# A change to a kernel

A Trainium2 kernel in raw Bass. Each change is traced through the code before it is run; then its result is given, and at the end why.

## The inputs

From the reference program:

~~~python
kernel_name = 'mk_decoder_postln_d1_seqx_r8_e1b203'
~~~

The reference program's inputs, by name, type and shape:

~~~text
x: float32 [1, 1024, 128]
ctx_1024: float32 [1, 6404, 128]
mask_SxS2_ik0: int32 [1024, 6404]
L0_attn_Wq: float32 [128, 128]
L0_attn_bq: float32 [128]
L0_attn_Wk: float32 [128, 8]
L0_attn_bk: float32 [8]
L0_attn_Wv: float32 [128, 8]
L0_attn_bv: float32 [8]
L0_attn_Wo: float32 [128, 128]
L0_attn_bo: float32 [128]
L0_xattn_Wq: float32 [128, 128]
L0_xattn_bq: float32 [128]
L0_xattn_Wk: float32 [128, 128]
L0_xattn_bk: float32 [128]
L0_xattn_Wv: float32 [128, 128]
L0_xattn_bv: float32 [128]
L0_xattn_Wo: float32 [128, 128]
L0_xattn_bo: float32 [128]
L0_ffn_router_w: float32 [8, 128]
L0_ffn_router_b: float32 [8]
L0_ffn_expert_w: float32 [8, 128, 128]
L0_ffn_expert_b: float32 [8, 128]
~~~

## The kernel

This version passes the check below. Parts that the changes do not touch are left out, as marked.

~~~python
from contextlib import ExitStack
from functools import partial
import concourse.bass as bass
from concourse import mybir
F32 = mybir.dt.float32
BF16 = mybir.dt.bfloat16
I32 = mybir.dt.int32
U8 = mybir.dt.uint8
ALU = mybir.AluOpType
ACT = mybir.ActivationFunctionType
AX = mybir.AxisListType
ds = bass.ds
P = 128
D = 128
Q = 1024
QT = Q // P
HEADS = 16
DH = D // HEADS
GH = 2
NG = HEADS // GH
KEYS = 6404
PAIR = 256
NP = -(-KEYS // PAIR)
KPAD = NP * PAIR
FRONT = KPAD - KEYS
NB = KPAD // P
SELF_PAIRS = Q // PAIR
MIN_PAIRS = 3
SPLIT = 3
SROWS = SPLIT * SPLIT * DH
PEN = SROWS
MAXROW = SROWS + 1
KR = MAXROW + SPLIT
CH = GH * PAIR // P
NBANK = GH * QT * PAIR // 512
E = 8
EPS = 1e-5
SCALE = float(DH) ** -0.5
PENALTY = -(2.0 ** 100)
VW = DH + 1
def decoder_layer(nc, t, out):
    ctx = ExitStack()
    with ctx:
        def sb(name, shape, dt=F32):
            return ctx.enter_context(nc.sbuf_tensor(name, shape, dt))
        def ps(name, shape):
            return ctx.enter_context(nc.psum_tensor(name, shape, F32))
        def sem(name):
            return ctx.enter_context(nc.semaphore(name))
        def dram(name, shape, dt):
            return nc.dram_tensor(name, shape, dt, kind="Internal").ap()
# ... lines 52 to 54 left out
        wq_x, wk_x, wv_x, wo_x = (sb(n, [P, D]) for n in ("wq_x", "wk_x", "wv_x", "wo_x"))
        wk_s, wv_s = sb("wk_s", [P, DH]), sb("wv_s", [P, DH])
        bq_s, bq_x, bk_x = sb("bq_s", [P, 1]), sb("bq_x", [P, 1]), sb("bk_x", [P, 1])
# ... lines 58 to 60 left out
        bo = sb("bo", [P, D])
        ident = sb("ident", [P, P])
        penI = sb("penI", [P, P], BF16)
        ones = sb("ones", [P, P], BF16)
        zrow = sb("zrow", [P, 512], BF16)
        Qs = sb("Qs", [P, HEADS, Q], BF16)
        Kself = sb("Kself", [P, Q], BF16)
        Kx = sb("Kx", [P, 3, GH, KPAD], BF16)
        prob = sb("prob", [P, CH, Q])
        Vs = sb("Vs", [P, Q // P, VW])
        Vx = sb("Vx", [P, NB, HEADS, VW])
        vst = sb("vst", [P, 2, GH, VW])
        real = sb("real", [P, NB])
        ctxs = sb("ctxs", [P, PAIR])
        kf = sb("kf", [P, PAIR])
        kr = sb("kr", [P, PAIR])
        vf = sb("vf", [P, 2, D])
        kp = sb("kp", [P, SPLIT, PAIR], BF16)
        gint = sb("gint", [P, QT, PAIR], I32)
        grow = sb("grow", [P, QT, PAIR], BF16)
        gcol = sb("gcol", [P, QT, PAIR], BF16)
        mx = sb("mx", [P, 2, GH * QT])
        mxt = sb("mxt", [P, GH * QT])
# ... lines 84 to 88 left out
        attn = sb("attn", [P, QT, D])
        cnt = sb("cnt", [P, NB])
        lp = sb("lp", [P, 2 * NB], BF16)
        sm = sb("sm", [P, 2, NP])
        down = sb("down", [P, NP])
        steer = sb("steer", [1, 4], I32)
        sc1 = sb("sc1", [P, 8])
        penr = sb("penr", [NB, P], BF16)
# ... lines 97 to 115 left out
        acc = Kx[:, 2, 1, :]
# ... lines 117 to 122 left out
        ST = [ps(f"ST{n}", [P, Q]) for n in range(2)]
        SR_BANK = (0, 1, 2, 0, 1, 2, 0, 1)
        SR_BACK = (2, 2, 4, 3, 3, 3, 3, 3)
        SR = [ps(f"SR{n}", [P, 512]) for n in range(2)]
        O = ps("O", [P, 512])
        M = ps("M", [P, 512])
        SR.append(M)
        sems = {n_: sem(n_) for n_ in (
            "in_x in_r bo_added in_w cst0 cst q_out k_out k_in krow s_k_ready s_k_ev s_k_parts s_v_ready vs_ones vs_made "
            "mask_in0 mask_in1 mask_used mask_added mask_counts counted flags flag_sums steered pen_made "
            "ctx_in x_k_ready x_k_ev x_k_parts kd_out x_v_ready vf_made vx_made kx_in0 kx_in1 kx_in2 "
            "v_staged grow_in grow_ready grow_free gcol_in gcol_ready gcol_free dve_chain "
            "passed we_in logits shifted router_exp coef coefT coefT_copied y_all y_bias f_sum f_res f_stats f_var f_std "
            "out_done stored").split()}
        for a_ in "sx":
            for n_ in ("q_ready q_parts q_in0 q_in row_ready row_free mx mx_turned mx_copied mx_chain mx_parts "
                       "max_in0 max_in1 col_ready exp pv o_copied o_turned rden normed aT aT_copied y res "
                       "stats var std x xT xT_copied").split():
                sems[f"{a_}_{n_}"] = sem(f"{a_}_{n_}")
        def S(name):
            return sems[name]
        block = ctx.enter_context(nc.Block())
        def kstack(a, g, rows, hh, start, size):
            if a == "s":
                return Kself[0:rows, ds(start, size)]
            return Kx[0:rows, g % 3, hh, ds(start, size)]
        def loop(eng, start, end):
            if isinstance(end, int):
                yield from range(start, end)
            else:
                with eng.Fori(start, end) as i:
                    yield i
        def at(eng, value):
            return value if isinstance(value, int) else eng.snap(value)
        def wait_count(eng, semaphore, value):
            eng.wait_ge(semaphore, value)
            eng.sem_inc(S("passed"), 1)
        def pe_attention(pe, a, n, n1, general):
            rows_r = SROWS if a == "s" else SROWS + 1
            def row_bank(g, U, i, j):
                pe.wait_ge(S(a + "_row_free"), U * NBANK + (j + 3 - SR_BACK[j]))
                hh = j // (NBANK // GH)
                for r in range(2):
                    qt = 2 * (j % (NBANK // GH)) + r
                    o = SR[SR_BANK[j]][:, r * PAIR:(r + 1) * PAIR]
                    mm = nc.tensor.matmul(o, Qs[0:rows_r, GH * g + hh, qt * P:(qt + 1) * P],
                                          kstack(a, g, rows_r, hh, i * PAIR, PAIR),
                                          start=True, stop=not general, skip_group_check=True)
                    if general:
                        mm = nc.tensor.matmul(o, penI[:, :], grow[:, qt, :], start=False, stop=True,
                                              skip_group_check=True)
                mm.then_inc(S(a + "_row_ready"), 1)
            def row_begin(U):
                if general:
                    pe.wait_ge(S("grow_ready"), U + 1)
            def row_end():
                if general:
                    pe.drain().then_inc(S("grow_free"), 1)
# ... lines 181 to 199 left out
            def values(T, i, b, back=0):
                pe.wait_ge(S(a + "_exp"), T * CH + (GH * b + GH + 2 - CH * back))
                if a == "x":
                    pe.wait_ge(S("v_staged"), T * 2 + (b + 1 - 2 * back))
                for hh in range(GH):
                    for half in range(2):
                        r = 32 * (2 * hh + half)
                        v = Vs[:, 2 * i + b, :] if a == "s" else vst[:, b, hh, :]
                        mm = nc.tensor.matmul(O[r:r + VW, :], v,
                                              prob[:, GH * b + hh, half * 512:(half + 1) * 512],
                                              start=False, stop=False, skip_group_check=True)
                mm.then_inc(S(a + "_pv"), 1)
            def clear_o(g):
                if g:
                    pe.wait_ge(S(a + "_o_copied"), g)
                nc.tensor.matmul(O[:, :], zrow[:, 0:P], zrow[:, :], start=True, stop=False,
                                 skip_group_check=True)
            def max_turn(g):
                pe.wait_ge(S(a + "_mx"), n1 * (g + 1))
                if g:
                    pe.wait_ge(S(a + "_mx_copied"), g)
                if g >= 2:
                    pe.wait_ge(S(a + "_normed"), g - 1)
                nc.tensor.transpose(M[0:GH * QT, 0:P], mx[:, g % 2, :], ident[:, :]) \
                    .then_inc(S(a + "_mx_turned"), 1)
            def o_turn(g):
                pe.wait_ge(S(a + "_o_copied"), g + 1)
                pe.wait_ge(S(a + "_mx_copied"), min(g + 2, NG))
                if g:
                    pe.wait_ge(S(a + "_normed"), g)
                for t_ in range(4):
                    mm = nc.tensor.transpose(M[:, t_ * P:(t_ + 1) * P], osb[:, t_ * P:(t_ + 1) * P],
                                             ident[:, :])
                mm.then_inc(S(a + "_o_turned"), 1)
            def loaded(g):
                if g == 1:
                    pe.wait_ge(S(a + "_q_in"), 16 * 9)
                if a == "x":
                    pe.wait_ge(S(f"kx_in{g % 3}"), n * (4 * 16 * (g // 3 + 1)))
# ... lines 239 to 256 left out
            def step(g, T, i, rg, ri, first=False, last=False):
                U = at(pe, T + n + 1) if rg < NG else None
                def rows(j):
                    if rg < NG:
                        row_bank(rg, U, ri, j)
                def before():
                    if not (first and g == 0):
                        values(T, (i - 1) % n if a == "s" else None, 1, back=1)
                if rg < NG:
                    row_begin(U)
                rows(0)
                if first:
                    rows(1), before(), rows(2)
                    pe.wait_ge(S(f"{a}_max_in{g % 2}"), 16 * SPLIT * (g // 2 + 1))
                    column(g, T, i, 0), rows(3), column(g, T, i, 1)
                else:
                    column(g, T, i, 0), rows(1)
                    if last and g + 1 < NG:
                        max_turn(g + 1)
                    before()
                    if last and g + 1 < NG:
                        pe.wait_ge(S(a + "_mx_copied"), g + 2)
                    elif g:
                        pe.wait_ge(S(a + "_normed"), g)
                    rows(2), column(g, T, i, 1), rows(3)
                rows(4), column(g, T, i, 2), rows(5)
                if first:
                    clear_o(g)
                values(T, i, 0), rows(6), column(g, T, i, 3), rows(7)
                if rg < NG:
                    row_end()
                if first and g:
                    if rg < NG:
                        pe.wait_ge(S(a + "_row_free"), U * NBANK + NBANK)
                    o_turn(g - 1)
            for g in range(NG):
                T0 = at(pe, n * g)
                step(g, T0, 0, g + 1, 1, first=True)
                for i in loop(pe, 1, n1):
                    step(g, at(pe, T0 + i), i, g + 1, i + 1)
                if g + 2 < NG:
                    loaded(g + 2)
                step(g, at(pe, T0 + n1), n1, g + 2, 0, last=True)
            values(at(pe, n * NG), n1 if a == "s" else None, 1, back=1)
            o_turn(NG - 1)
        def act_attention(act, a, n):
            def step(T):
                for c in range(CH):
                    act.wait_ge(S(a + "_col_ready"), T * CH + (c + 1))
                    if c % GH == 0:
                        act.wait_ge(S(a + "_pv"), T * 2 + (c // GH + 1))
                    nc.scalar.activation(prob[:, c, :], ST[c % 2][:, :], ACT.Exp).then_inc(S(a + "_exp"), 1)
            def copy_o(g):
                act.wait_ge(S(a + "_pv"), n * (2 * (g + 1)) + 2)
                if g:
                    act.wait_ge(S(a + "_o_turned"), g)
                nc.scalar.copy(osb[:, :], O[:, :]).then_inc(S(a + "_o_copied"), 1)
            for g in range(NG):
                T0 = at(act, n * g)
                if g:
                    copy_o(g - 1)
                step(T0)
                with act.Fori(1, n) as i:
                    step(at(act, T0 + i))
            copy_o(NG - 1)
        def dve_attention(dve, a, n, n1):
            parts = [0]
            def row_max(g, U, j, first):
                dve.wait_ge(S(a + "_row_ready"), U * NBANK + (j + 1))
                o = mx[:, g % 2, 2 * j:2 * j + 2] if first else mxt[:, 2 * j:2 * j + 2]
                nc.vector.tensor_reduce(o, SR[SR_BANK[j]][:, :].rearrange("p (r k) -> p r k", r=2), AX.X,
                                        ALU.max).then_inc(S(a + "_row_free"), 1)
            def row_later(g, U, updates):
                for j in range(NBANK):
                    row_max(g, U, j, False)
                dve.wait_ge(S(a + "_row_free"), U * NBANK + (NBANK + 2))
                nc.vector.tensor_tensor(mx[:, g % 2, :], mx[:, g % 2, :], mxt[:, :], ALU.max) \
                    .then_inc(S(a + "_mx"), 1)
                (dve.wait_ge if a == "s" else partial(wait_count, dve))(S(a + "_mx"), updates)
            def split_max(g):
                def chain(ins):
                    parts[0] += 1
                    ins.then_inc(S(a + "_mx_chain"), 1)
                    dve.wait_ge(S(a + "_mx_chain"), parts[0])
                dve.wait_ge(S(a + "_mx_turned"), g + 1)
                if g:
                    dve.wait_ge(S(f"{a}_max_in{(g - 1) % 2}"), 16 * SPLIT * ((g - 1) // 2 + 1))
                nc.vector.tensor_scalar(negm[:, :], M[0:GH * QT, 0:P], -1.0, None, ALU.mult) \
                    .then_inc(S(a + "_mx_copied"), 1)
                dve.wait_ge(S(a + "_mx_copied"), g + 1)
                chain(nc.vector.tensor_copy(mxp[:, 0, :], negm[:, :]))
                chain(nc.vector.tensor_tensor(negr[:, :], negm[:, :], mxp[:, 0, :], ALU.subtract))
                chain(nc.vector.tensor_copy(mxp[:, 1, :], negr[:, :]))
                chain(nc.vector.tensor_tensor(negm[:, :], negr[:, :], mxp[:, 1, :], ALU.subtract))
                nc.vector.tensor_copy(mxp[:, 2, :], negm[:, :]).then_inc(S(a + "_mx_parts"), 1)
                dve.wait_ge(S(a + "_mx_parts"), g + 1)
            def normalise(g):
                dve.wait_ge(S(a + "_o_turned"), g + 1)
                o = M[:, :].rearrange("p (t h f r) -> p t h f r", t=4, h=GH, f=2)
                nc.vector.reciprocal(rden[:, :, :], M[:, :].rearrange("p (t s r) -> p t s r", t=4, s=4)
                                     [:, :, :, DH]).then_inc(S(a + "_rden"), 1)
                dve.wait_ge(S(a + "_rden"), g + 1)
                rd = rden[:, :, :].rearrange("p t (h f) -> p t h f", h=GH)
                for hh in range(GH):
                    for half in range(2):
                        h0 = (GH * g + hh) * DH
                        ins = nc.vector.tensor_tensor(
                            attn[:, 4 * half:4 * half + 4, h0:h0 + DH], o[:, :, hh, half, 0:DH],
                            rd[:, :, hh, half].unsqueeze(2).to_broadcast([P, 4, DH]), ALU.mult)
                ins.then_inc(S(a + "_normed"), 1)
# ... lines 367 to 375 left out
            for g in range(NG):
                T0 = at(dve, n * g)
                done = at(dve, n1 * (g + 1))
                if g + 1 < NG:
                    row_later(g + 1, at(dve, T0 + n + 1), done + 1)
                if g:
                    normalise(g - 1)
                if g + 1 < NG:
                    for i in loop(dve, 1, n1):
                        row_later(g + 1, at(dve, T0 + n + 1 + i), done + 1 + i)
                    U = at(dve, T0 + n + n)
                    for j in range(NBANK):
                        if g + 2 < NG:
                            row_max(g + 2, U, j, True)
                        if j == 1:
                            split_max(g + 1)
            normalise(NG - 1)
        def sp_max_rows(sp, a, g):
            sp.wait_ge(S(a + "_mx_parts"), g + 1)
            for k in range(SPLIT):
                sp.dma_start(Qs[MAXROW + k:MAXROW + k + 1, GH * g:GH * (g + 1), :]
                             .rearrange("o h (t f) -> o (h t) f", f=P),
                             mxp[:, k, :]).then_inc(S(f"{a}_max_in{g % 2}"), 16)
        def split3(e, src, rest, parts, chain):
            chain(e.tensor_copy(parts[0], src))
            chain(e.tensor_tensor(rest, src, parts[0], ALU.subtract))
            chain(e.tensor_copy(parts[1], rest))
            chain(e.tensor_tensor(src, rest, parts[1], ALU.subtract))
            chain(e.tensor_copy(parts[2], src))
        def chainer(eng, name):
            n_ = [0]
            def chain(ins):
                n_[0] += 1
                ins.then_inc(S(name), 1)
                eng.wait_ge(S(name), n_[0])
            return chain
        @block.sync
        def _(sp):
            def load(dst, src, name):
                sp.dma_start(dst, src).then_inc(S(name), 16)
# ... lines 416 to 420 left out
            for h in range(2):
                load(Kself[PEN:PEN + 1, h * 512:(h + 1) * 512], zrow[0:1, :], "krow")
            def stack_q(a, beside=None):
                base = {"s": 0, "x": 1}[a]
                for k in range(SPLIT):
                    sp.wait_ge(S(a + "_q_parts"), 2 * k + 1)
                    load(qd[k], qp[:, k, :], "q_out")
                if beside:
                    beside()
                sp.wait_ge(S("q_out"), 48 * (base + 1))
                for name, h0, h1 in (("_q_in0", 0, GH), ("_q_in", GH, HEADS)):
                    for k in range(SPLIT):
                        for b in range(SPLIT):
                            r = (k * SPLIT + b) * DH
                            load(Qs[r:r + DH, h0:h1, :],
                                 qd[k].rearrange("(h d) q -> d h q", d=DH)[:, h0:h1, :], a + name)
                    if name == "_q_in0" and a == "s":
                        sp.wait_ge(S("k_out"), 48)
                        for k in range(SPLIT):
                            load(Kself[k * SPLIT * DH:(k + 1) * SPLIT * DH, :], ksd[:, :], "k_in")
            def k_out():
                sp.wait_ge(S("s_k_parts"), 5)
                for b in range(SPLIT):
                    load(ksd[b * DH:(b + 1) * DH, :], kp8[b], "k_out")
# ... lines 445 to 454 left out
            for k in range(SPLIT):
                load(tail[1 + k, :].rearrange("(a b) -> a b", a=NB), ones[0:NB, :], "krow")
            sp.wait_ge(S("bo_added"), 1)
            load(bo[:, :], t["bo_x"].rearrange("(o f) -> o f", o=1).to_broadcast([P, D]), "in_w")
            for g in range(NG):
                sp_max_rows(sp, "s", g)
            sp.wait_ge(S("steered"), 1)
            p0 = sp.snap(sp.value_load(steer[0:1, 0:1], min_val=0, max_val=NP - MIN_PAIRS))
            n = sp.snap(sp.value_load(steer[0:1, 1:2], min_val=MIN_PAIRS, max_val=NP))
            sp.wait_ge(S("pen_made"), 1)
            load(tail[0, :].rearrange("(a b) -> a b", a=NB), penr[:, :], "krow")
            n1 = sp.snap(sp.value_load(steer[0:1, 3:4], min_val=MIN_PAIRS - 1, max_val=NP - 1))
            def k_parts_out(i):
                wait_count(sp, S("x_k_parts"), i * 5 + 5)
                for b in range(SPLIT):
                    sp.dma_start(kd[:, b * DH:(b + 1) * DH, ds(i * PAIR, PAIR)], kp[:, b, :]) \
                        .then_inc(S("kd_out"), 16)
            sp.dma_start(ctxs[:, :], t["ctxT"][:, ds(p0 * PAIR, PAIR)]).then_inc(S("ctx_in"), 16)
            with sp.Fori(0, n1) as i:
                p = sp.snap(nc.s_assert_within(p0 + i + 1, 0, NP - 1))
                wait_count(sp, S("x_v_ready"), i + 1)
                sp.dma_start(ctxs[:, :], t["ctxT"][:, ds(p * PAIR, PAIR)]).then_inc(S("ctx_in"), 16)
                k_parts_out(i)
            k_parts_out(n1)
            wait_count(sp, S("kd_out"), n * 48)
            sp.wait_ge(S("krow"), 16 * (3 + SPLIT + 1))
            def load_k(g):
                if g >= 3:
                    wait_count(sp, S("x_pv"), n * (2 * (g - 2)) + 2)
                with sp.Fori(0, n) as i:
                    p = sp.snap(nc.s_assert_within(p0 + i, 0, NP - 1))
                    for k in range(SPLIT):
                        sp.dma_start(Kx[k * SPLIT * DH:(k + 1) * SPLIT * DH, g % 3, :, ds(i * PAIR, PAIR)],
                                     kd[GH * g:GH * (g + 1), :, ds(i * PAIR, PAIR)].rearrange("h r k -> r h k")) \
                            .then_inc(S(f"kx_in{g % 3}"), 16)
                    sp.dma_start(Kx[PEN:KR, g % 3, :, ds(i * PAIR, PAIR)],
                                 tail[:, ds(p * PAIR, PAIR)].rearrange("r (o k) -> r o k", o=1)
                                 .to_broadcast([1 + SPLIT, GH, PAIR])) \
                        .then_inc(S(f"kx_in{g % 3}"), 16)
            sp.wait_ge(S("counted"), 1)
            for g in range(3):
                load_k(g)
            stack_q("x")
            for g in range(NG):
                sp_max_rows(sp, "x", g)
                if g >= 1 and g + 2 < NG:
                    load_k(g + 2)
            sp.wait_ge(S("x_normed"), NG)
            load(we, t["we"].rearrange("d (e o) -> d e o", e=E), "we_in")
            for q in range(QT):
# ... lines 505 to 508 left out
        def _(pool):
            g_ = nc.gpsimd
            g_.memset(ident[:, :], 0.0).then_inc(S("cst0"), 1)
            g_.memset(penI[:, :], 0.0).then_inc(S("cst0"), 1)
            g_.memset(real[:, :], 1.0).then_inc(S("cst0"), 1)
# ... lines 514 to 518 left out
            g_.affine_select(out=real[:, :], in_=real[:, :], compare_op=ALU.is_ge, fill=0.0, base=-FRONT,
                             pattern=[[P, NB]], channel_multiplier=1).then_inc(S("cst"), 1)
            g_.memset(ones[:, :], 1.0).then_inc(S("cst"), 1)
            g_.memset(zrow[:, :], 0.0).then_inc(S("cst"), 1)
            g_.memset(eps[:, :], EPS).then_inc(S("cst"), 1)
            half = KPAD // 4
            def load_mask(q):
                if q >= 2:
                    pool.wait_ge(S("mask_used"), 4 * (q - 1))
                pool.dma_start(maskI[q % 2], t["mask"][q * P:(q + 1) * P, :]).then_inc(S(f"mask_in{q % 2}"), 16)
# ... lines 529 to 532 left out
            for q in range(QT):
# ... lines 534 to 544 left out
                if q + 2 < QT:
                    load_mask(q + 2)
            g_.tensor_copy(acc[:, :], acc8).then_inc(S("mask_counts"), 1)
            pool.wait_ge(S("steered"), 1)
            n = pool.snap(pool.value_load(steer[0:1, 1:2], min_val=MIN_PAIRS, max_val=NP))
            n1 = pool.snap(pool.value_load(steer[0:1, 3:4], min_val=MIN_PAIRS - 1, max_val=NP - 1))
            general = pool.snap(pool.value_load(steer[0:1, 2:3], min_val=0, max_val=1))
            def stage_v(g, T, i, b):
                wait_count(pool, S("x_pv"), T * 2 + (b + 1))
                g_.tensor_copy(vst[:, b, :, :], Vx[:, ds(i * 2 + b, 1), GH * g:GH * (g + 1), :]
                               .rearrange("p o h d -> p (o h) d")).then_inc(S("v_staged"), 1)
            def gen_fetch(dst, view, U, i):
                wait_count(pool, S(view + "_free"), U + 1)
                pool.dma_start(gint[:, :, :], t["mask"].rearrange("(t p) k -> p t k", p=P)
                               [:, :, ds(i * PAIR, PAIR)]).then_inc(S(view + "_in"), 16)
                wait_count(pool, S(view + "_in"), U * 16 + 16)
                g_.tensor_scalar(dst[:, :, :], gint[:, :, :], 0.0, None, ALU.is_equal) \
                    .then_inc(S(view + "_ready"), 1)
                wait_count(pool, S(view + "_ready"), U + 1)
            def stream(gen):
# ... lines 565 to 570 left out
                def step(g, T, i, gr, ir):
                    if gen:
                        gen_fetch(gcol, "gcol", T, i)
                        if gr < NG:
                            gen_fetch(grow, "grow", pool.snap(T + n + 1), ir)
                    stage_v(g, T, i, 0)
                    stage_v(g, T, i, 1)
                for g in range(NG):
# ... lines 579 to 581 left out
                    step(g, pool.snap(T0 + n1), n1, g + 2, 0)
            wait_count(pool, S("vx_made"), n * 4)
            with pool.If(general == 1):
                stream(True)
            with pool.Else():
                stream(False)
        def layer_norm(dve, a, chain):
            dve.wait_ge(S(a + "_res"), QT)
            for q in range(QT):
                nc.vector.bn_stats(stat[:, q, :], x[:, q, :]).then_inc(S(a + "_stats"), 1)
            for q in range(QT):
                dve.wait_ge(S(a + "_stats"), q + 1)
                nc.vector.bn_aggr(mv[:, q, :], stat[:, q, :]).then_inc(S(a + "_var"), 1)
            dve.wait_ge(S(a + "_std"), 1)
            chain(nc.vector.reciprocal(rstd[:, :], rstd[:, :]))
        @block.vector
        def _(dve):
# ... lines 599 to 602 left out
            def scaled_q(a, bq):
                dve.wait_ge(S(a + "_q_ready"), 1)
                dve.wait_ge(S("in_x" if a == "s" else "in_w"), 16 * (7 if a == "s" else 13))
                ch(v.tensor_scalar(qf, ST[0][:, :], bq[:, 0:1], SCALE, ALU.add, ALU.mult))
                n_ = [0]
                def c2(ins):
                    n_[0] += 1
                    ins.then_inc(S(a + "_q_parts"), 1)
                    dve.wait_ge(S(a + "_q_parts"), n_[0])
                split3(v, qf, qr, [qp[:, b, :] for b in range(SPLIT)], c2)
            scaled_q("s", bq_s)
            dve.wait_ge(S("s_k_ready"), 1)
            v.tensor_scalar(kf8, ST[1][0:DH, :], bk_s[:, 0:1], None, ALU.add).then_inc(S("s_k_ev"), 1)
            dve.wait_ge(S("s_k_ev"), 1)
            split3(v, kf8, kr8, [kp8[b] for b in range(SPLIT)], chainer(dve, "s_k_parts"))
            dve.wait_ge(S("s_v_ready"), 1)
            dve.wait_ge(S("vs_ones"), 1)
            v.tensor_tensor(Vs[:, :, 0:DH], M[:, 0:QT * DH].rearrange("p (b d) -> p b d", d=DH),
                            bv_s[:, :].unsqueeze(1).to_broadcast([P, QT, DH]), ALU.add) \
                .then_inc(S("vs_made"), 1)
            dve.wait_ge(S("in_r"), 32)
            add_bo = lambda: v.tensor_tensor(x[:, :, :], x[:, :, :], bo[:, :].unsqueeze(1)
                                             .to_broadcast([P, QT, D]), ALU.add)
            add_bo().then_inc(S("bo_added"), 1)
            dve.wait_ge(S("bo_added"), 1)
            dve_attention(dve, "s", SELF_PAIRS, SELF_PAIRS - 1)
            def project_out(a):
                dve.wait_ge(S(a + "_aT"), 1)
                v.tensor_copy(aT, ST[0][:, :]).then_inc(S(a + "_aT_copied"), 1)
                for h in range(2):
                    dve.wait_ge(S(a + "_y"), h + 1)
                    w = slice(4 * h, 4 * h + 4)
                    v.tensor_tensor(x[:, w, :], x[:, w, :], ST[1][:, h * 512:(h + 1) * 512]
                                    .rearrange("p (t d) -> p t d", d=D), ALU.add).then_inc(S(a + "_res"), 4)
                layer_norm(dve, a, ch)
                for q in range(QT):
                    v.tensor_scalar(x[:, q, :], x[:, q, :], mv[:, q, 0:1], rstd[:, q:q + 1],
                                    ALU.subtract, ALU.mult).then_inc(S(a + "_x"), 1)
                dve.wait_ge(S(a + "_xT"), 1)
                v.tensor_copy(xT[:, :], ST[0][:, :]).then_inc(S(a + "_xT_copied"), 1)
            dve.wait_ge(S("counted"), 1)
            ch(v.tensor_copy(cnt[:, :], M[:, 0:NB]))
            ch(v.tensor_scalar(lp[:, 0:NB], cnt[:, :], float(Q), None, ALU.is_lt))
            v.scalar_tensor_tensor(out=lp[:, NB:2 * NB], in0=cnt[:, :], scalar=0.0, in1=lp[:, 0:NB],
                                   op0=ALU.is_gt, op1=ALU.mult).then_inc(S("flags"), 1)
            dve.wait_ge(S("flag_sums"), 1)
            ch(v.tensor_reduce(sm[:, 0, :], M[:, 64:64 + NB].rearrange("p (k b) -> p k b", b=2), AX.X, ALU.max))
            ch(v.tensor_reduce(sc1[:, 1:2], M[:, 64 + NB:64 + 2 * NB], AX.X, ALU.max))
            ch(v.tensor_scalar(sm[:, 0, :], sm[:, 0, :], 0.0, None, ALU.is_gt))
            dve.wait_ge(S("in_w"), 16 * 13)
            ch(v.tensor_tensor(sm[:, 1, :], sm[:, 0, :], down[:, :], ALU.mult))
            ch(v.tensor_reduce(sc1[:, 2:3], sm[:, 1, :], AX.X, ALU.max))
            ch(v.tensor_scalar(sc1[:, 3:4], sc1[:, 2:3], 0.0, None, ALU.is_equal))
            ch(v.tensor_scalar(sc1[:, 4:5], sc1[:, 1:2], 0.0, None, ALU.is_gt))
            ch(v.tensor_tensor(sc1[:, 5:6], sc1[:, 3:4], sc1[:, 4:5], ALU.max))
            ch(v.tensor_scalar(sc1[:, 6:7], sc1[:, 5:6], float(NP), None, ALU.mult))
            ch(v.tensor_tensor(sc1[:, 6:7], sc1[:, 6:7], sc1[:, 2:3], ALU.max))
            ch(v.tensor_scalar(sc1[:, 6:7], sc1[:, 6:7], float(MIN_PAIRS), None, ALU.max))
            ch(v.tensor_scalar(sc1[:, 7:8], sc1[:, 6:7], -1.0, float(NP), ALU.mult, ALU.add))
            ch(v.tensor_copy(steer[0:1, 0:1], sc1[0:1, 7:8]))
            ch(v.tensor_copy(steer[0:1, 1:2], sc1[0:1, 6:7]))
            ch(v.tensor_scalar(steer[0:1, 3:4], sc1[0:1, 6:7], -1.0, None, ALU.add))
            v.tensor_copy(steer[0:1, 2:3], sc1[0:1, 5:6]).then_inc(S("steered"), 1)
            ch(v.tensor_scalar(sc1[:, 0:1], sc1[:, 5:6], -PENALTY, PENALTY, ALU.mult, ALU.add))
            v.tensor_scalar(penr[:, :], M[0:NB, 192:192 + P], float(Q), sc1[0:NB, 0:1], ALU.is_equal,
                            ALU.mult).then_inc(S("pen_made"), 1)
            dve.wait_ge(S("pen_made"), 1)
            n = dve.snap(dve.value_load(steer[0:1, 1:2], min_val=MIN_PAIRS, max_val=NP))
            n1 = dve.snap(dve.value_load(steer[0:1, 3:4], min_val=MIN_PAIRS - 1, max_val=NP - 1))
            p0 = dve.snap(dve.value_load(steer[0:1, 0:1], min_val=0, max_val=NP - MIN_PAIRS))
            with dve.Fori(0, n) as i:
                dve.wait_ge(S("x_k_ready"), i + 1)
                v.tensor_scalar(kf[:, :], ST[0][:, 0:PAIR], bk_x[:, 0:1], None, ALU.add).then_inc(S("x_k_ev"), 1)
                dve.wait_ge(S("x_v_ready"), i + 1)
                for b in range(2):
                    blk = dve.snap(nc.s_assert_within((p0 + i) * 2 + b, 0, NB - 1))
                    dst = Vx[:, ds(i * 2 + b, 1), :, :].rearrange("p o h d -> p (o h) d")
                    v.tensor_tensor(vf[:, b, :], ST[1][:, b * D:(b + 1) * D], bv_x[:, :], ALU.add) \
                        .then_inc(S("vf_made"), 1)
                    dve.wait_ge(S("vf_made"), i * 2 + (b + 1))
                    v.tensor_scalar(dst[:, :, 0:DH], vf[:, b, :].rearrange("p (h d) -> p h d", d=DH),
                                    real[:, ds(blk, 1)], None, ALU.mult).then_inc(S("vx_made"), 1)
                    v.tensor_copy(dst[:, :, DH:DH + 1], real[:, ds(blk, 1)].unsqueeze(1)
                                  .to_broadcast([P, HEADS, 1])).then_inc(S("vx_made"), 1)
                c5 = dve.snap(i * 5)
                k_ = [0]
                def part(ins):
                    k_[0] += 1
                    ins.then_inc(S("x_k_parts"), 1)
                    wait_count(dve, S("x_k_parts"), c5 + k_[0])
                wait_count(dve, S("x_k_ev"), i + 1)
                wait_count(dve, S("kd_out"), i * 48)
                split3(v, kf[:, :], kr[:, :], [kp[:, b, :] for b in range(SPLIT)], part)
                dve.wait_ge(S("vx_made"), i * 4 + 4)
            project_out("s")
            scaled_q("x", bq_x)
            dve.wait_ge(S("in_w"), 16 * 13)
            ch(add_bo())
            dve_attention(dve, "x", n, n1)
            project_out("x")
            dve.wait_ge(S("logits"), 1)
            L = M[:, 0:QT * E].rearrange("p (t e) -> p t e", e=E)
            def bc(a):
                return a.unsqueeze(2).to_broadcast([P, QT, E])
            ch(v.tensor_tensor(lg[:, 0], L, br[:, :].unsqueeze(1).to_broadcast([P, QT, E]), ALU.add))
            ch(v.tensor_reduce(rsm[:, 0, :], lg[:, 0], AX.X, ALU.max))
            ch(v.tensor_tensor(lg[:, 1], lg[:, 0], bc(rsm[:, 0, :]), ALU.subtract))
            v.tensor_tensor(lg[:, 3], lg[:, 0], bc(rsm[:, 0, :]), ALU.is_equal).then_inc(S("shifted"), 1)
            dve.wait_ge(S("shifted"), 1)
            ch(v.tensor_tensor(lg[:, 3], lg[:, 3], down[:, NP - E:NP].unsqueeze(1).to_broadcast([P, QT, E]), ALU.mult))
# ... lines 713 to 716 left out
            ch(v.reciprocal(rsm[:, 3, :], rsm[:, 2, :]))
            v.tensor_tensor(lg[:, 5], lg[:, 4], bc(rsm[:, 3, :]), ALU.mult).then_inc(S("coef"), 1)
            for h in range(2):
                dve.wait_ge(S("y_bias"), h + 1)
# ... lines 721 to 724 left out
            for u in range(0, 2 * QT, 2):
                dve.wait_ge(S("y_all"), u + 2)
                for e in range(E // 2):
                    for r in range(2):
# ... lines 729 to 732 left out
                        v.scalar_tensor_tensor(
                            out=x[:, q, :], in0=ST[(u // 2) % 2][:, r * 512 + e * D:r * 512 + (e + 1) * D],
                            scalar=lg[:, 5, q, col:col + 1], in1=x[:, q, :],
                            op0=ALU.mult, op1=ALU.add).then_inc(S("f_sum"), 1)
                        done += 1
            dve.wait_ge(S("f_sum"), done)
            dve.sem_inc(S("f_res"), QT)
            layer_norm(dve, "f", ch)
            for q in range(QT):
                v.tensor_scalar(attn[:, q, :], x[:, q, :], mv[:, q, 0:1], rstd[:, q:q + 1],
                                ALU.subtract, ALU.mult).then_inc(S("out_done"), 1)
        @block.scalar
        def _(act):
            def std(a):
                act.wait_ge(S(a + "_var"), QT)
                act.wait_ge(S("cst"), 7)
                nc.scalar.activation(rstd[:, :], mv[:, :, 1], ACT.Sqrt, bias=eps[:, 0:1]).then_inc(S(a + "_std"), 1)
            act.dma_start(wq_s[:, :], t["wq_s"]).then_inc(S("in_x"), 16)
            act.dma_start(wk_s[:, :], t["wk_s"]).then_inc(S("in_x"), 16)
            act.dma_start(wv_s[:, :], t["wv_s"]).then_inc(S("in_x"), 16)
            act.dma_start(bq_s[:, :], t["bq_s"].rearrange("(p o) -> p o", o=1)).then_inc(S("in_x"), 16)
            act.dma_start(bk_s[:, :], t["bk_s"].rearrange("(p o) -> p o", o=1)).then_inc(S("in_x"), 16)
            act.dma_start(bv_s[:, :], t["bv_s"].rearrange("(o f) -> o f", o=1).to_broadcast([P, DH])) \
                .then_inc(S("in_x"), 16)
            act.preload_act_table(ACT.Exp)
            act.sem_inc(S("s_exp"), 2)
            act_attention(act, "s", SELF_PAIRS)
            std("s")
            act.wait_ge(S("steered"), 1)
            n = act.snap(act.value_load(steer[0:1, 1:2], min_val=MIN_PAIRS, max_val=NP))
            act.preload_act_table(ACT.Exp)
            act.sem_inc(S("x_exp"), 2)
            act_attention(act, "x", n)
            std("x")
            act.wait_ge(S("shifted"), 1)
            nc.scalar.activation(lg[:, 2], lg[:, 1], ACT.Exp).then_inc(S("router_exp"), 1)
            act.wait_ge(S("coefT"), 1)
            for h in range(2):
                nc.scalar.copy(coefT[:, h * 512:(h + 1) * 512], SR[h][0:E, :]).then_inc(S("coefT_copied"), 1)
            std("f")
        @block.tensor
        def _(pe):
            mmul = nc.tensor.matmul
            pe.wait_ge(S("in_x"), 16 * 7)
            def project_q(a, w):
                for h in range(2):
                    mm = mmul(ST[0][:, h * 512:(h + 1) * 512], w[:, :], xT[:, h * 512:(h + 1) * 512],
                              start=True, stop=True)
                mm.then_inc(S(a + "_q_ready"), 1)
            project_q("s", wq_s)
            for h in range(2):
                mm = mmul(ST[1][0:DH, h * 512:(h + 1) * 512], wk_s[:, :], xT[:, h * 512:(h + 1) * 512],
                          start=True, stop=True)
            mm.then_inc(S("s_k_ready"), 1)
            for b in range(Q // P):
                mm = mmul(M[:, b * DH:(b + 1) * DH], xT[:, b * P:(b + 1) * P], wv_s[:, :], start=True, stop=True)
            mm.then_inc(S("s_v_ready"), 1)
            pe.wait_ge(S("cst"), 7)
            pe.wait_ge(S("vs_made"), 1)
            pe.wait_ge(S("krow"), 16 * 3)
            pe.wait_ge(S("s_q_in0"), 16 * 9)
            pe.wait_ge(S("k_in"), 16 * 3)
            pe.wait_ge(S("s_k_ev"), 1)
            pe.wait_ge(S("s_q_parts"), 5)
            pe.sem_inc(S("s_pv"), 2)
            pe_attention(pe, "s", SELF_PAIRS, SELF_PAIRS - 1, False)
            pe.wait_ge(S("s_normed"), NG)
            pe.wait_ge(S("mask_counts"), 1)
            for j in range(NB):
                mm = mmul(M[:, j:j + 1], acc[:, j * P:(j + 1) * P], ones[:, 0:1], start=True, stop=True)
            mm.then_inc(S("counted"), 1)
            pe.wait_ge(S("flags"), 1)
            mmul(M[:, 64:64 + 2 * NB], ones[:, :], lp[:, :], start=True, stop=True)
            nc.tensor.transpose(M[0:NB, 192:192 + P], cnt[:, :], ident[:, :]).then_inc(S("flag_sums"), 1)
            pe.wait_ge(S("steered"), 1)
            n = pe.snap(pe.value_load(steer[0:1, 1:2], min_val=MIN_PAIRS, max_val=NP))
            n1 = pe.snap(pe.value_load(steer[0:1, 3:4], min_val=MIN_PAIRS - 1, max_val=NP - 1))
            general = pe.snap(pe.value_load(steer[0:1, 2:3], min_val=0, max_val=1))
            pe.wait_ge(S("in_w"), 16 * 13)
            with pe.Fori(0, n) as i:
                pe.wait_ge(S("ctx_in"), i * 16 + 16)
                pe.wait_ge(S("vx_made"), i * 4)
                mmul(ST[0][:, 0:PAIR], wk_x[:, :], ctxs[:, :], start=True, stop=True).then_inc(S("x_k_ready"), 1)
                for b in range(2):
                    mm = mmul(ST[1][:, b * D:(b + 1) * D], ctxs[:, b * P:(b + 1) * P], wv_x[:, :],
                              start=True, stop=True)
                mm.then_inc(S("x_v_ready"), 1)
            def project_out(a, w):
                pe.wait_ge(S(a + "_normed"), NG)
                if a == "s":
                    pe.wait_ge(S("vx_made"), n * 4)
                for q in range(QT):
                    mm = nc.tensor.transpose(ST[0][:, q * P:(q + 1) * P], attn[:, q, :], ident[:, :])
                mm.then_inc(S(a + "_aT"), 1)
                pe.wait_ge(S(a + "_aT_copied"), 1)
                for q in range(QT):
                    mm = mmul(ST[1][:, q * D:(q + 1) * D], aT[:, q * P:(q + 1) * P], w[:, :], start=True, stop=True)
                    if q % 4 == 3:
                        mm.then_inc(S(a + "_y"), 1)
                pe.wait_ge(S(a + "_x"), QT)
                for q in range(QT):
                    mm = nc.tensor.transpose(ST[0][:, q * P:(q + 1) * P], x[:, q, :], ident[:, :])
                mm.then_inc(S(a + "_xT"), 1)
                pe.wait_ge(S(a + "_xT_copied"), 1)
# ... lines 837 to 869 left out
def kernel(**inputs):
# ... lines 871 to 889 left out
    for name, v in laid.items():
        v = np.ascontiguousarray(v)
        arrays["in_" + name] = v
        t[name] = nc.dram_tensor("in_" + name, v.shape, mybir.dt.from_np(v.dtype), kind="ExternalInput").ap()
    out = nc.dram_tensor("out_0", (Q, D), F32, kind="ExternalOutput").ap()
# ... lines 895 to 898 left out
~~~

## The check

Each version is built for the chip and then run in the instruction-level simulator with its race detector on. The run must end, and the outputs must be finite and agree with the reference within bounds. A version can fail by a data race, a semaphore race, a deadlock, NaN or inf, wrong values, a read of memory that it has not written, or a refusal by the build. The simulator fills memory that was never written with NaN and refuses most reads of bytes that still belong to an earlier tile.

## Change 1, to the kernel above

~~~diff
--- before.py
+++ after.py
@@ -71,6 +71,7 @@
         Vx = sb("Vx", [P, NB, HEADS, VW])
         vst = sb("vst", [P, 2, GH, VW])
         real = sb("real", [P, NB])
+        ctxn = sb("ctxn", [P, PAIR])
         ctxs = sb("ctxs", [P, PAIR])
         kf = sb("kf", [P, PAIR])
         kr = sb("kr", [P, PAIR])
@@ -130,7 +131,7 @@
         sems = {n_: sem(n_) for n_ in (
             "in_x in_r bo_added in_w cst0 cst q_out k_out k_in krow s_k_ready s_k_ev s_k_parts s_v_ready vs_ones vs_made "
             "mask_in0 mask_in1 mask_used mask_added mask_counts counted flags flag_sums steered pen_made "
-            "ctx_in x_k_ready x_k_ev x_k_parts kd_out x_v_ready vf_made vx_made kx_in0 kx_in1 kx_in2 "
+            "ctx_in ctx_moved x_k_ready x_k_ev x_k_parts kd_out x_v_ready vf_made vx_made kx_in0 kx_in1 kx_in2 "
             "v_staged grow_in grow_ready grow_free gcol_in gcol_ready gcol_free dve_chain "
             "passed we_in logits shifted router_exp coef coefT coefT_copied y_all y_bias f_sum f_res f_stats f_var f_std "
             "out_done stored").split()}
@@ -157,7 +158,7 @@
         def wait_count(eng, semaphore, value):
             eng.wait_ge(semaphore, value)
             eng.sem_inc(S("passed"), 1)
-        def pe_attention(pe, a, n, n1, general):
+        def pe_attention(pe, a, n, n1, general, beside=None):
             rows_r = SROWS if a == "s" else SROWS + 1
             def row_bank(g, U, i, j):
                 pe.wait_ge(S(a + "_row_free"), U * NBANK + (j + 3 - SR_BACK[j]))
@@ -225,6 +226,8 @@
             def o_turn(g):
                 pe.wait_ge(S(a + "_o_copied"), g + 1)
                 pe.wait_ge(S(a + "_mx_copied"), min(g + 2, NG))
+                if a == "s" and g == NG - 1:
+                    pe.wait_ge(S("pen_made"), 1)
                 if g:
                     pe.wait_ge(S(a + "_normed"), g)
                 for t_ in range(4):
@@ -294,6 +297,8 @@
                 step(g, T0, 0, g + 1, 1, first=True)
                 for i in loop(pe, 1, n1):
                     step(g, at(pe, T0 + i), i, g + 1, i + 1)
+                    if beside and g == NG - 1:
+                        beside[i]()
                 if g + 2 < NG:
                     loaded(g + 2)
                 step(g, at(pe, T0 + n1), n1, g + 2, 0, last=True)
@@ -319,7 +324,7 @@
                 with act.Fori(1, n) as i:
                     step(at(act, T0 + i))
             copy_o(NG - 1)
-        def dve_attention(dve, a, n, n1):
+        def dve_attention(dve, a, n, n1, beside=None):
             parts = [0]
             def row_max(g, U, j, first):
                 dve.wait_ge(S(a + "_row_ready"), U * NBANK + (j + 1))
@@ -389,6 +394,8 @@
                             row_max(g + 2, U, j, True)
                         if j == 1:
                             split_max(g + 1)
+            if beside:
+                beside()
             normalise(NG - 1)
         def sp_max_rows(sp, a, g):
             sp.wait_ge(S(a + "_mx_parts"), g + 1)
@@ -469,11 +476,11 @@
                 for b in range(SPLIT):
                     sp.dma_start(kd[:, b * DH:(b + 1) * DH, ds(i * PAIR, PAIR)], kp[:, b, :]) \
                         .then_inc(S("kd_out"), 16)
-            sp.dma_start(ctxs[:, :], t["ctxT"][:, ds(p0 * PAIR, PAIR)]).then_inc(S("ctx_in"), 16)
+            sp.dma_start(ctxn[:, :], t["ctxT"][:, ds(p0 * PAIR, PAIR)]).then_inc(S("ctx_in"), 16)
             with sp.Fori(0, n1) as i:
                 p = sp.snap(nc.s_assert_within(p0 + i + 1, 0, NP - 1))
-                wait_count(sp, S("x_v_ready"), i + 1)
-                sp.dma_start(ctxs[:, :], t["ctxT"][:, ds(p * PAIR, PAIR)]).then_inc(S("ctx_in"), 16)
+                wait_count(sp, S("ctx_moved"), i + 1)
+                sp.dma_start(ctxn[:, :], t["ctxT"][:, ds(p * PAIR, PAIR)]).then_inc(S("ctx_in"), 16)
                 k_parts_out(i)
             k_parts_out(n1)
             wait_count(sp, S("kd_out"), n * 48)
@@ -492,9 +499,10 @@
                                  .to_broadcast([1 + SPLIT, GH, PAIR])) \
                         .then_inc(S(f"kx_in{g % 3}"), 16)
             sp.wait_ge(S("counted"), 1)
-            for g in range(3):
-                load_k(g)
+            load_k(0)
             stack_q("x")
+            load_k(1)
+            load_k(2)
             for g in range(NG):
                 sp_max_rows(sp, "x", g)
                 if g >= 1 and g + 2 < NG:
@@ -625,7 +633,34 @@
                                              .to_broadcast([P, QT, D]), ALU.add)
             add_bo().then_inc(S("bo_added"), 1)
             dve.wait_ge(S("bo_added"), 1)
-            dve_attention(dve, "s", SELF_PAIRS, SELF_PAIRS - 1)
+            def steering():
+                dve.wait_ge(S("counted"), 1)
+                ch(v.tensor_copy(cnt[:, :], M[:, 0:NB]))
+                ch(v.tensor_scalar(lp[:, 0:NB], cnt[:, :], float(Q), None, ALU.is_lt))
+                v.scalar_tensor_tensor(out=lp[:, NB:2 * NB], in0=cnt[:, :], scalar=0.0, in1=lp[:, 0:NB],
+                                       op0=ALU.is_gt, op1=ALU.mult).then_inc(S("flags"), 1)
+                dve.wait_ge(S("flag_sums"), 1)
+                ch(v.tensor_reduce(sm[:, 0, :], M[:, 64:64 + NB].rearrange("p (k b) -> p k b", b=2), AX.X, ALU.max))
+                ch(v.tensor_reduce(sc1[:, 1:2], M[:, 64 + NB:64 + 2 * NB], AX.X, ALU.max))
+                ch(v.tensor_scalar(sm[:, 0, :], sm[:, 0, :], 0.0, None, ALU.is_gt))
+                dve.wait_ge(S("in_w"), 16 * 13)
+                ch(v.tensor_tensor(sm[:, 1, :], sm[:, 0, :], down[:, :], ALU.mult))
+                ch(v.tensor_reduce(sc1[:, 2:3], sm[:, 1, :], AX.X, ALU.max))
+                ch(v.tensor_scalar(sc1[:, 3:4], sc1[:, 2:3], 0.0, None, ALU.is_equal))
+                ch(v.tensor_scalar(sc1[:, 4:5], sc1[:, 1:2], 0.0, None, ALU.is_gt))
+                ch(v.tensor_tensor(sc1[:, 5:6], sc1[:, 3:4], sc1[:, 4:5], ALU.max))
+                ch(v.tensor_scalar(sc1[:, 6:7], sc1[:, 5:6], float(NP), None, ALU.mult))
+                ch(v.tensor_tensor(sc1[:, 6:7], sc1[:, 6:7], sc1[:, 2:3], ALU.max))
+                ch(v.tensor_scalar(sc1[:, 6:7], sc1[:, 6:7], float(MIN_PAIRS), None, ALU.max))
+                ch(v.tensor_scalar(sc1[:, 7:8], sc1[:, 6:7], -1.0, float(NP), ALU.mult, ALU.add))
+                ch(v.tensor_copy(steer[0:1, 0:1], sc1[0:1, 7:8]))
+                ch(v.tensor_copy(steer[0:1, 1:2], sc1[0:1, 6:7]))
+                ch(v.tensor_scalar(steer[0:1, 3:4], sc1[0:1, 6:7], -1.0, None, ALU.add))
+                v.tensor_copy(steer[0:1, 2:3], sc1[0:1, 5:6]).then_inc(S("steered"), 1)
+                ch(v.tensor_scalar(sc1[:, 0:1], sc1[:, 5:6], -PENALTY, PENALTY, ALU.mult, ALU.add))
+                v.tensor_scalar(penr[:, :], M[0:NB, 192:192 + P], float(Q), sc1[0:NB, 0:1], ALU.is_equal,
+                                ALU.mult).then_inc(S("pen_made"), 1)
+            dve_attention(dve, "s", SELF_PAIRS, SELF_PAIRS - 1, steering)
             def project_out(a):
                 dve.wait_ge(S(a + "_aT"), 1)
                 v.tensor_copy(aT, ST[0][:, :]).then_inc(S(a + "_aT_copied"), 1)
@@ -640,39 +675,11 @@
                                     ALU.subtract, ALU.mult).then_inc(S(a + "_x"), 1)
                 dve.wait_ge(S(a + "_xT"), 1)
                 v.tensor_copy(xT[:, :], ST[0][:, :]).then_inc(S(a + "_xT_copied"), 1)
-            dve.wait_ge(S("counted"), 1)
-            ch(v.tensor_copy(cnt[:, :], M[:, 0:NB]))
-            ch(v.tensor_scalar(lp[:, 0:NB], cnt[:, :], float(Q), None, ALU.is_lt))
-            v.scalar_tensor_tensor(out=lp[:, NB:2 * NB], in0=cnt[:, :], scalar=0.0, in1=lp[:, 0:NB],
-                                   op0=ALU.is_gt, op1=ALU.mult).then_inc(S("flags"), 1)
-            dve.wait_ge(S("flag_sums"), 1)
-            ch(v.tensor_reduce(sm[:, 0, :], M[:, 64:64 + NB].rearrange("p (k b) -> p k b", b=2), AX.X, ALU.max))
-            ch(v.tensor_reduce(sc1[:, 1:2], M[:, 64 + NB:64 + 2 * NB], AX.X, ALU.max))
-            ch(v.tensor_scalar(sm[:, 0, :], sm[:, 0, :], 0.0, None, ALU.is_gt))
-            dve.wait_ge(S("in_w"), 16 * 13)
-            ch(v.tensor_tensor(sm[:, 1, :], sm[:, 0, :], down[:, :], ALU.mult))
-            ch(v.tensor_reduce(sc1[:, 2:3], sm[:, 1, :], AX.X, ALU.max))
-            ch(v.tensor_scalar(sc1[:, 3:4], sc1[:, 2:3], 0.0, None, ALU.is_equal))
-            ch(v.tensor_scalar(sc1[:, 4:5], sc1[:, 1:2], 0.0, None, ALU.is_gt))
-            ch(v.tensor_tensor(sc1[:, 5:6], sc1[:, 3:4], sc1[:, 4:5], ALU.max))
-            ch(v.tensor_scalar(sc1[:, 6:7], sc1[:, 5:6], float(NP), None, ALU.mult))
-            ch(v.tensor_tensor(sc1[:, 6:7], sc1[:, 6:7], sc1[:, 2:3], ALU.max))
-            ch(v.tensor_scalar(sc1[:, 6:7], sc1[:, 6:7], float(MIN_PAIRS), None, ALU.max))
-            ch(v.tensor_scalar(sc1[:, 7:8], sc1[:, 6:7], -1.0, float(NP), ALU.mult, ALU.add))
-            ch(v.tensor_copy(steer[0:1, 0:1], sc1[0:1, 7:8]))
-            ch(v.tensor_copy(steer[0:1, 1:2], sc1[0:1, 6:7]))
-            ch(v.tensor_scalar(steer[0:1, 3:4], sc1[0:1, 6:7], -1.0, None, ALU.add))
-            v.tensor_copy(steer[0:1, 2:3], sc1[0:1, 5:6]).then_inc(S("steered"), 1)
-            ch(v.tensor_scalar(sc1[:, 0:1], sc1[:, 5:6], -PENALTY, PENALTY, ALU.mult, ALU.add))
-            v.tensor_scalar(penr[:, :], M[0:NB, 192:192 + P], float(Q), sc1[0:NB, 0:1], ALU.is_equal,
-                            ALU.mult).then_inc(S("pen_made"), 1)
             dve.wait_ge(S("pen_made"), 1)
             n = dve.snap(dve.value_load(steer[0:1, 1:2], min_val=MIN_PAIRS, max_val=NP))
             n1 = dve.snap(dve.value_load(steer[0:1, 3:4], min_val=MIN_PAIRS - 1, max_val=NP - 1))
             p0 = dve.snap(dve.value_load(steer[0:1, 0:1], min_val=0, max_val=NP - MIN_PAIRS))
             with dve.Fori(0, n) as i:
-                dve.wait_ge(S("x_k_ready"), i + 1)
-                v.tensor_scalar(kf[:, :], ST[0][:, 0:PAIR], bk_x[:, 0:1], None, ALU.add).then_inc(S("x_k_ev"), 1)
                 dve.wait_ge(S("x_v_ready"), i + 1)
                 for b in range(2):
                     blk = dve.snap(nc.s_assert_within((p0 + i) * 2 + b, 0, NB - 1))
@@ -757,9 +764,18 @@
             act.preload_act_table(ACT.Exp)
             act.sem_inc(S("s_exp"), 2)
             act_attention(act, "s", SELF_PAIRS)
-            std("s")
+            act.wait_ge(S("in_w"), 16 * 13)
             act.wait_ge(S("steered"), 1)
             n = act.snap(act.value_load(steer[0:1, 1:2], min_val=MIN_PAIRS, max_val=NP))
+            with act.Fori(0, n) as i:
+                act.wait_ge(S("ctx_in"), i * 16 + 16)
+                act.wait_ge(S("x_v_ready"), i)
+                nc.scalar.copy(ctxs[:, :], ctxn[:, :]).then_inc(S("ctx_moved"), 1)
+                act.wait_ge(S("x_k_ready"), i + 1)
+                act.wait_ge(S("x_k_parts"), i * 5)
+                nc.scalar.activation(kf[:, :], ST[0][:, 0:PAIR], ACT.Identity, bias=bk_x[:, 0:1]) \
+                    .then_inc(S("x_k_ev"), 1)
+            std("s")
             act.preload_act_table(ACT.Exp)
             act.sem_inc(S("x_exp"), 2)
             act_attention(act, "x", n)
@@ -795,24 +811,27 @@
             pe.wait_ge(S("s_k_ev"), 1)
             pe.wait_ge(S("s_q_parts"), 5)
             pe.sem_inc(S("s_pv"), 2)
-            pe_attention(pe, "s", SELF_PAIRS, SELF_PAIRS - 1, False)
-            pe.wait_ge(S("s_normed"), NG)
-            pe.wait_ge(S("mask_counts"), 1)
-            for j in range(NB):
-                mm = mmul(M[:, j:j + 1], acc[:, j * P:(j + 1) * P], ones[:, 0:1], start=True, stop=True)
-            mm.then_inc(S("counted"), 1)
-            pe.wait_ge(S("flags"), 1)
-            mmul(M[:, 64:64 + 2 * NB], ones[:, :], lp[:, :], start=True, stop=True)
-            nc.tensor.transpose(M[0:NB, 192:192 + P], cnt[:, :], ident[:, :]).then_inc(S("flag_sums"), 1)
+            def count_dead():
+                pe.wait_ge(S("s_normed"), NG - 1)
+                pe.wait_ge(S("mask_counts"), 1)
+                for j in range(NB):
+                    mm = mmul(M[:, j:j + 1], acc[:, j * P:(j + 1) * P], ones[:, 0:1], start=True, stop=True)
+                mm.then_inc(S("counted"), 1)
+            def sum_flags():
+                pe.wait_ge(S("flags"), 1)
+                mmul(M[:, 64:64 + 2 * NB], ones[:, :], lp[:, :], start=True, stop=True)
+                nc.tensor.transpose(M[0:NB, 192:192 + P], cnt[:, :], ident[:, :]).then_inc(S("flag_sums"), 1)
+            pe_attention(pe, "s", SELF_PAIRS, SELF_PAIRS - 1, False, {1: count_dead, 2: sum_flags})
             pe.wait_ge(S("steered"), 1)
             n = pe.snap(pe.value_load(steer[0:1, 1:2], min_val=MIN_PAIRS, max_val=NP))
             n1 = pe.snap(pe.value_load(steer[0:1, 3:4], min_val=MIN_PAIRS - 1, max_val=NP - 1))
             general = pe.snap(pe.value_load(steer[0:1, 2:3], min_val=0, max_val=1))
             pe.wait_ge(S("in_w"), 16 * 13)
             with pe.Fori(0, n) as i:
-                pe.wait_ge(S("ctx_in"), i * 16 + 16)
+                pe.wait_ge(S("ctx_moved"), i + 1)
+                pe.wait_ge(S("x_k_ev"), i)
+                mmul(ST[0][:, 0:PAIR], wk_x[:, :], ctxs[:, :], start=True, stop=True).then_inc(S("x_k_ready"), 1)
                 pe.wait_ge(S("vx_made"), i * 4)
-                mmul(ST[0][:, 0:PAIR], wk_x[:, :], ctxs[:, :], start=True, stop=True).then_inc(S("x_k_ready"), 1)
                 for b in range(2):
                     mm = mmul(ST[1][:, b * D:(b + 1) * D], ctxs[:, b * P:(b + 1) * P], wv_x[:, :],
                               start=True, stop=True)
@@ -821,6 +840,7 @@
                 pe.wait_ge(S(a + "_normed"), NG)
                 if a == "s":
                     pe.wait_ge(S("vx_made"), n * 4)
+                    pe.wait_ge(S("x_k_ev"), n)
                 for q in range(QT):
                     mm = nc.tensor.transpose(ST[0][:, q * P:(q + 1) * P], attn[:, q, :], ident[:, :])
                 mm.then_inc(S(a + "_aT"), 1)
~~~

### Trace

1. The hunks in order.
- New SBUF `ctxn` [P, 256] F32, 1 KiB per partition.
- New semaphore `ctx_moved`.
- `pe_attention` takes `beside`. `o_turn(NG-1)` for "s" also waits `pen_made` >= 1. In group 7, `beside[i]()` runs after each middle step.
- `dve_attention` takes `beside`, called before `normalise(NG - 1)`.
- SP: context DMAs go to `ctxn` and wait `ctx_moved`. `load_k(1)` and `load_k(2)` follow `stack_q("x")`.
- DVE: the steering code becomes `steering()`. The `kf` evacuation leaves the loop.
- ACT: waits `in_w`, runs a loop over n (copy `ctxn` to `ctxs`, write `kf` from ST[0]), and `std("s")` follows it.
- PE: `count_dead` and `sum_flags` are called inside self attention on bank M. The K/V loop waits `ctx_moved` and `x_k_ev`. `project_out("s")` also waits `x_k_ev` >= n.

2. Space and semaphores. The growth is 1 KiB, and several allocations are left out (lines 84 to 88, 97 to 115), so the total cannot be formed. The printed names give 32768 for Qs, 79872 for Kx, 29952 for Vx, 16384 for prob, 16384 for gint, grow and gcol, and about 17 KiB more, below the 208 KiB the Trainium skill calls usable (SBUF), with the left-out buffers on top. Some risk remains. Semaphores come to 64 plus 60, or 124, under the 256 on the core, of which some are reserved.

3. Are the `beside` keys all hit? For "s", n1 = 3, so `loop(pe, 1, n1)` yields the integers 1 and 2. The dict has 1 and 2, used only when g == 7. "x" passes nothing, so a register index never reaches the dict.

4. Is M free when `count_dead` writes it? M is also SR[2], used by row banks j = 2 and 5 and by the turns. In group 7 `rg` is 8, equal to NG, in the first and middle steps and 9 in the last, so `rows` does nothing; `max_turn` needs g + 1 < NG and is skipped. The only M writer inside group 7 is `o_turn(6)` at the end of the first step. Its readers are in `normalise(6)`, whose `normed` increment makes 7. `count_dead` waits `s_normed` >= NG - 1 = 7. DVE has by then executed every row_max of group 7 and `split_max(7)`, all ahead of `normalise(6)` in a strict FIFO, and `o_turn(6)` already waited `mx_copied` >= 8. Closed.

5. Does start=True in M disturb the open accumulation in O? The Trainium skill (PSUM) says the clear covers one 2 KiB bank on the quadrants written. O and M are [P, 512] F32 each, a bank apiece, so O keeps its bits. Nothing accumulates in M.

6. M between PE and DVE in steering. PE writes columns 0..51 and raises `counted`; DVE copies them to `cnt` under `ch`, then raises `flags`. `sum_flags` waits `flags` before writing 64..167 and 192..319, raising `flag_sums` on the later transpose; matmuls complete in order (TensorE). DVE reads until `pen_made`. The next PE write to M is `o_turn(7)`, behind `pen_made` >= 1. Closed by that added line.

7. Could that form a cycle? DVE order: `normalise(6)`, `steering()`, `normalise(7)`. Steering needs `counted` (PE after step 1), `flag_sums` (PE after step 2) and `in_w` 208. The last `in_w` load on SP is printed ahead of `sp_max_rows("s")` and waits only `bo_added`, raised before attention. PE in step 2 needs `s_exp` from ACT and `s_normed` >= 7; ACT needs nothing from DVE there. `count_dead` needs `mask_counts` from Pool, whose inner mask lines are partly left out; the printed part waits nothing later. No cycle in what is printed.

8. ST[0] and ST[1] handover. PE formerly waited `s_normed` >= NG before the K/V loop. Is the last Exp still covered? The final `values(32, .., 1, back=1)` waits `s_exp` >= 128 + 6 - 4 = 130, which is the seeded 2 plus all 32 * 4 Exps. Every ACT read of both ST tensors is done. Closed.

9. K/V loop, trip 0. SP fills `ctxn`; ACT waits `ctx_in` >= 16 and `x_v_ready` >= 0, copies, `ctx_moved` = 1. PE waits 1 and `x_k_ev` >= 0, writes ST[0], then waits `vx_made` >= 0 and writes ST[1]. ACT waits `x_k_ready` >= 1, `x_k_parts` >= 0, writes `kf`, `x_k_ev` = 1. DVE waits `x_v_ready` >= 1, makes V, then waits `x_k_ev` >= 1 and `kd_out` >= 0, and splits.

10. Middle trip i. `ctxn` is refilled only after `ctx_moved` >= i, so the earlier copy has read it, and one DMA at a time raises `ctx_in`. `ctxs` is overwritten after `x_v_ready` >= i; that increment is on the last V matmul, and the K matmul precedes it. `kf` is overwritten after `x_k_parts` >= 5i, all five split ops of trip i-1, including the one writing `kf`. ST[0] is rewritten after `x_k_ev` >= i. ST[1] after `vx_made` >= 4i, which follows both ST[1] reads through `vf_made`. `kp` is guarded by `kd_out` >= 48i.

11. Last trip n-1. SP issues 1 + n1 = n context loads; `ctx_in` reaches 16n, matching ACT's last wait. SP trip i blocks in `k_parts_out(i)` on DVE trip i, which needs ACT and PE trip i and `kd_out` from SP trip i-1, all already fed by the context load issued earlier. No cycle.

12. Operands on ACT. PSUM read, SBUF fp32 write, [P,1] bias: legal. `bk_x` and the weights are covered by `in_w` >= 208, the full count waited on before. Any left-out view that shared `kf` is consumed before `steered`, so `kf` is not written early. Identity is in every table set (ScalarE); Exp is preloaded again after `std("s")`.

13. `std("s")` after the loop: `s_var` comes from `project_out("s")`, needing PE's `vx_made` >= 4n and `x_k_ev` >= n, both met once ACT's loop ends. The latter also orders ACT's ST[0] read before PE's transposes. Closed.

14. Split `load_k`. `stack_q("x")` needs `x_q_parts`, which follows self projection and not `kx_in1` or `kx_in2` in any printed line. Do Kx writes now meet q staging? The loads of all three slots used to be issued ahead of `stack_q("x")`, and nothing ordered them against `scaled_q("x")`, so in a version that passes the staging views cannot share those bytes. `loaded(g)` waits `kx_in{g % 3}`; the prologue calling it for the first groups is in left-out pe_attention lines. `load_k(2)`, over `acc`, still follows `counted`. For g < 3 there is no inner wait, so `sp_max_rows("x", 0)` is only delayed.

15. Forecast. Every moved access met a wait. The riskiest new access is `count_dead` writing M in the middle of self attention, closed by `pe.wait_ge(S("s_normed"), NG - 1)` and, on exit, by the `pen_made` wait in `o_turn`. What remains is left-out allocation and prologue lines. A pass is expected.

Verdict before the run: it passes the check (chance of passing: 87 in 100).

### Result

The version passed the check.

## Why change 1 passed

A near version failed with a data race:

~~~text
PsumBankConflict: PSUM bank conflict (core 0): PE WRITE(ST0) and the earlier Activation READ(ST0) both use PSUM bank 0, partitions 0-31, and nothing orders them: the earlier instruction is Activation instruction #152 and engine PE is only synchronized with Activation instructions through #151.
Prior Instruction I-5390 : ACT Activation wait:S[x_k_parts]>=R[Activation_tmp_5387] out=[dt.float32@kf_set:[[256, 128], [1, 256]]] in=[dt.float32@ST0_set:[[1024, 128], [1, 256]], dt.float32@bk_x_set:[[1, 128], [1, 1]], 1, 0] func=ActivationFunctionType.Identity  update:S[x_k_ev]++1
[cut]
~~~

From that version to this one:

~~~diff
--- before.py
+++ after.py
@@ -841,4 +841,5 @@
                 if a == "s":
                     pe.wait_ge(S("vx_made"), n * 4)
+                    pe.wait_ge(S("x_k_ev"), n)
                 for q in range(QT):
                     mm = nc.tensor.transpose(ST[0][:, q * P:(q + 1) * P], attn[:, q, :], ident[:, :])
~~~

The easiest place to break was the hand-back of ST[0] to PE after the K/V loop. Previously DVE evacuated it with `v.tensor_scalar(kf[:, :], ST[0][:, 0:PAIR], ...)`, before that trip's `vx_made` increments on the same in-order engine. So `pe.wait_ge(S("vx_made"), n * 4)` also covered the ST[0] read.

The change moves that read to ACT. In the last trip, DVE's `vx_made` work waits `x_v_ready`, and DVE waits `x_k_ev` only afterwards. PE's in-loop `pe.wait_ge(S("x_k_ev"), i)` reaches only n-1. Only `pe.wait_ge(S("x_k_ev"), n)` in `project_out` orders the last ACT read before the transposes into ST[0].

The near version lacks that line. Its message names PE WRITE(ST0) against Activation #152, the Identity read that updates `x_k_ev`, with PE synchronized only through #151. #151 is likely the last `ctxs` copy, known to PE through `ctx_moved` >= n.

The rule comes from the message and the Trainium skill's PSUM page: two engines on one bank and quadrant must be ordered. The code shows which semaphore supplies the order. The page says an actual overlap is a hardware error on the chip; neither version's chip run is given (not run).

The trace in hindsight. The forecast was right. Step 13 decided it: the `x_k_ev` wait "also orders ACT's ST[0] read before PE's transposes".

False words:
- Step 2, "64 plus 60, or 124": the printed names give 63 plus 60, or 123.
- Step 2, "about 17 KiB more": the remaining printed SBUF names add to 19348 bytes, about 18.9 KiB.
- Step 13, "both met once ACT's loop ends": only `x_k_ev` >= n is; the last `vx_made` increments come from DVE and may follow.

Steps 2, 7, 12 and 14 rested partly on left-out allocations, Pool mask lines, views or prologue. The pass settles, for the simulator, that the build fits, that no cycle stops the run, and that no reported fault comes from `kf8` aliasing or the later `load_k` calls.

To carry over. When a PSUM read moves to another engine, check each later writer's wait: a semaphore that covered the read through the old engine's program order may no longer cover the last trip.
